# A change to a kernel

A Trainium2 kernel in Tile for eight cores. Each change is traced through the code before it is run; then its result is given, and at the end why.

## The reference

~~~python
import numpy as np
import jax
import jax.numpy as jnp
def _softmax(x, axis=-1):
    return jax.nn.softmax(x, axis=axis)
def _gelu(x):
    return jax.nn.gelu(x, approximate=True)
def _silu(x):
    return jax.nn.silu(x)
def _sigmoid(x):
    return jax.nn.sigmoid(x)
def _layernorm(x, axis=-1, eps=1e-05):
    m = jnp.mean(x, axis=axis, keepdims=True)
    v = jnp.var(x, axis=axis, keepdims=True)
    return (x - m) / jnp.sqrt(v + eps)
def _scatter_add(tgt, idx, src, axis=0):
    return tgt.at[idx].add(src)
def _segment_sum(src, seg, n):
    return jax.ops.segment_sum(src, seg, n)
kernel_name = 'mk_adaln_d1_jaxref_r4_58890e'
def setup_float32(seed: int=0):
    np.random.seed(seed)
    _w = jnp.asarray
    def _L0_attn_setup():
        import jax, jax.numpy as jnp
        import numpy as np
        B, T, EMB, HEADS = (4, 512, 256, 16)
        CHUNK = EMB // HEADS
        key = jax.random.key(0)
        kx, kq, kk, kv, ku = jax.random.split(key, 5)
        s = CHUNK ** (-0.5)
        return {'x': jax.random.normal(kx, (B, T, EMB), jnp.float32), 'Wq': jax.random.normal(kq, (CHUNK, CHUNK), jnp.float32) * s, 'Wk': jax.random.normal(kk, (CHUNK, CHUNK), jnp.float32) * s, 'Wv': jax.random.normal(kv, (CHUNK, CHUNK), jnp.float32) * s, 'Wu': jax.random.normal(ku, (EMB, EMB), jnp.float32) * EMB ** (-0.5), 'bu': jnp.zeros((EMB,), jnp.float32)}
    _L0_attn_in = _L0_attn_setup()
    def _L0_ffn_setup():
        import jax, jax.numpy as jnp
        import numpy as np
        E = 16
        K = 4
        NG = 4
        TG = 2
        SCALE = 2.5
        NORM_TOPK = True
        H = 256
        I = 128
        SH_I = I * 2
        B, S = (2, 512)
        key = jax.random.key(0)
        ks = jax.random.split(key, 9)
        def w(k, shape, fan_in):
            return jax.random.normal(k, shape, jnp.float32) * (1.0 / np.sqrt(fan_in))
        return {'hidden_states': jax.random.normal(ks[0], (B, S, H), jnp.float32), 'gate_w': w(ks[1], (E, H), H), 'gate_bias': jnp.zeros((E,), jnp.float32), 'Wg': w(ks[2], (E, I, H), H), 'Wu': w(ks[3], (E, I, H), H), 'Wd': w(ks[4], (E, H, I), I), 'Ws_g': w(ks[5], (SH_I, H), H), 'Ws_u': w(ks[6], (SH_I, H), H), 'Ws_d': w(ks[7], (H, SH_I), SH_I)}
    _L0_ffn_in = _L0_ffn_setup()
    _L0_c = _w((lambda *s: np.random.randn(*s).astype(np.float32) * 0.05)(1, 256))
    _L0_wmod = _w((lambda *s: np.random.randn(*s).astype(np.float32) * 0.05)(256, 6 * 256) * 256 ** (-0.5))
    _d = {'L0_attn_x': _L0_attn_in['x'], 'L0_attn_Wq': _L0_attn_in['Wq'], 'L0_attn_Wk': _L0_attn_in['Wk'], 'L0_attn_Wv': _L0_attn_in['Wv'], 'L0_attn_Wu': _L0_attn_in['Wu'], 'L0_attn_bu': _L0_attn_in['bu'], 'L0_ffn_gate_w': _L0_ffn_in['gate_w'], 'L0_ffn_gate_bias': _L0_ffn_in['gate_bias'], 'L0_ffn_Wg': _L0_ffn_in['Wg'], 'L0_ffn_Wu': _L0_ffn_in['Wu'], 'L0_ffn_Wd': _L0_ffn_in['Wd'], 'L0_ffn_Ws_g': _L0_ffn_in['Ws_g'], 'L0_ffn_Ws_u': _L0_ffn_in['Ws_u'], 'L0_ffn_Ws_d': _L0_ffn_in['Ws_d'], 'L0_c': _L0_c, 'L0_wmod': _L0_wmod}
    _x0 = _d['L0_attn_x']
    _d['L0_attn_x'] = jax.random.normal(jax.random.fold_in(jax.random.key(0), 1), (1, 4096, 256), dtype=_x0.dtype)
    del _x0
    return _d
def reference_float32(L0_attn_x, L0_attn_Wq, L0_attn_Wk, L0_attn_Wv, L0_attn_Wu, L0_attn_bu, L0_ffn_gate_w, L0_ffn_gate_bias, L0_ffn_Wg, L0_ffn_Wu, L0_ffn_Wd, L0_ffn_Ws_g, L0_ffn_Ws_u, L0_ffn_Ws_d, L0_c, L0_wmod):
    def _L0_attn_ref(x, Wq, Wk, Wv, Wu, bu):
        import jax, jax.numpy as jnp
        import numpy as np
        B, T, EMB, HEADS = (4, 512, 256, 16)
        CHUNK = EMB // HEADS
        b, t, d = x.shape
        h = HEADS
        c = d // h
        xh = x.reshape(b, t, h, c)
        scale = d ** (-0.25)
        q = jnp.einsum('bthc,oc->btho', xh, Wq) * scale
        k = jnp.einsum('bthc,oc->btho', xh, Wk) * scale
        v = jnp.einsum('bthc,oc->btho', xh, Wv)
        scores = jnp.einsum('bihc,bjhc->bhij', q, k)
        i = jnp.arange(t)[:, None]
        j = jnp.arange(t)[None, :]
        scores = jnp.where(j > i, -jnp.inf, scores)
        attn = jax.nn.softmax(scores, axis=-1)
        y = jnp.einsum('bhij,bjhc->bihc', attn, v).reshape(b, t, d)
        return y @ Wu.T + bu
    def _L0_ffn_ref(hidden_states, gate_w, gate_bias, Wg, Wu, Wd, Ws_g, Ws_u, Ws_d):
        import jax, jax.numpy as jnp
        import numpy as np
        E = 16
        K = 4
        NG = 4
        TG = 2
        SCALE = 2.5
        NORM_TOPK = True
        H = 256
        I = 128
        SH_I = I * 2
        B, S = (2, 512)
        x = hidden_states
        b, s, h = x.shape
        n = b * s
        xf = x.reshape(n, h)
        logits = xf @ gate_w.T
        scores = jax.nn.sigmoid(logits)
        sfc = scores + gate_bias
        epg = E // NG
        grp = sfc.reshape(n, NG, epg)
        g_scores = jax.lax.top_k(grp, 2)[0].sum(-1)
        _, gidx = jax.lax.top_k(g_scores, TG)
        gmask = jax.nn.one_hot(gidx, NG, dtype=sfc.dtype).sum(1)
        emask = jnp.repeat(gmask, epg, axis=1)
        masked = jnp.where(emask > 0, sfc, -jnp.inf)
        _, topk_idx = jax.lax.top_k(masked, K)
        topk_w = jnp.take_along_axis(scores, topk_idx, axis=1)
        if K > 1 and NORM_TOPK:
            topk_w = topk_w / (topk_w.sum(-1, keepdims=True) + 1e-20)
        topk_w = topk_w * SCALE
        cw = (jax.nn.one_hot(topk_idx, E, dtype=topk_w.dtype) * topk_w[..., None]).sum(1)
        hg = jnp.einsum('nh,eih->nei', xf, Wg)
        hu = jnp.einsum('nh,eih->nei', xf, Wu)
        act = jax.nn.silu(hg) * hu
        y = jnp.einsum('nei,ne,ehi->nh', act, cw, Wd)
        shared = jax.nn.silu(xf @ Ws_g.T) * (xf @ Ws_u.T) @ Ws_d.T
        y = y + shared
        return (x + y.reshape(b, s, h)).astype(hidden_states.dtype)
    x = L0_attn_x
    mod = (_silu(L0_c) @ L0_wmod).reshape(L0_c.shape[0], 6, 1, -1)
    sa, ca, ga, sb, cb, gb = (mod[:, 0], mod[:, 1], mod[:, 2], mod[:, 3], mod[:, 4], mod[:, 5])
    ga = (2 * (ga >= 0) - 1) * jnp.maximum(jnp.abs(ga), 0.25)
    gb = (2 * (gb >= 0) - 1) * jnp.maximum(jnp.abs(gb), 0.25)
    h = _layernorm(x, axis=-1) * (1 + ca) + sa
    x = x + ga * _L0_attn_ref(h, L0_attn_Wq, L0_attn_Wk, L0_attn_Wv, L0_attn_Wu, L0_attn_bu)
    h = _layernorm(x, axis=-1) * (1 + cb) + sb
    x = x + gb * _L0_ffn_ref(h, L0_ffn_gate_w, L0_ffn_gate_bias, L0_ffn_Wg, L0_ffn_Wu, L0_ffn_Wd, L0_ffn_Ws_g, L0_ffn_Ws_u, L0_ffn_Ws_d)
    return x
_drawn_inputs = setup_float32
def setup_float32(seed=0):
    import zlib
    import numpy as np
    out = dict(_drawn_inputs(seed))
    spreads = {'L0_attn_bu': (0.0, 0.1), 'L0_ffn_gate_bias': (0.0, 0.1)}
    factors = {}
    for name, (base, spread) in spreads.items():
        noise = np.random.default_rng([zlib.crc32(name.encode()), seed]).standard_normal(out[name].shape)
        drawn = base * np.exp(spread * noise) if base else spread * noise
        out[name] = jnp.asarray(drawn.astype(out[name].dtype))
    for name, factor in factors.items():
        out[name] = (out[name] * factor).astype(out[name].dtype)
    return out
def setup_inputs():
    return {k: jnp.asarray(v).astype(jnp.bfloat16) for k, v in setup_float32(0).items()}
def reference(**inputs):
    out = reference_float32(**{k: v.astype(jnp.float32) for k, v in inputs.items()})
    return jax.tree.map(lambda v: v.astype(jnp.bfloat16), out)
~~~

## The kernel

This version passes the check below. Parts that the changes do not touch are left out, as marked.

~~~python
from contextlib import ExitStack
import numpy as np
import ml_dtypes
from concourse import mybir, bass
from concourse.libnrt import (
    PhysicalAddress,
    get_dma_mask_from_physical,
    logical_to_physical_core_id,
)
ACT = mybir.ActivationFunctionType
ALU = mybir.AluOpType
AX = mybir.AxisListType
F32 = mybir.dt.float32
BF = mybir.dt.bfloat16
# ... lines 15 to 17 left out
T, D, H, C = 4096, 256, 16, 16
NB = 32
NQ = 512
# ... lines 21 to 26 stand in the diff
    ident = np.eye(128, dtype=np.float32)
    bm = np.zeros((128, 8, 32), np.float32)
    for p in range(128):
# ... lines 30 to 34 left out
    sel = np.zeros((128, 16, 128), np.float32)
    for e in range(16):
        sel[e, e, :] = 1.0
# ... lines 38 to 54 left out
def kernel(tc, ins, outs):
    nc = tc.nc
    V, S, G, P, SP = nc.vector, nc.scalar, nc.gpsimd, nc.tensor, nc.sync
# ... lines 58 to 62 left out
    def bc(ap, shape):
        return ap.to_broadcast(shape)
    with (
        tc.sbuf_pool(name="cst", bufs=1) as cst,
        tc.sbuf_pool(name="wk", bufs=2) as wk,
        tc.sbuf_pool(name="wst", bufs=24) as wst,
        tc.sbuf_pool(name="wks", bufs=3) as wks,
        tc.sbuf_pool(name="w1", bufs=1) as w1,
        tc.sbuf_pool(name="qpool", bufs=8) as qpool,
        tc.sbuf_pool(name="hpool", bufs=1) as hpool,
        tc.sbuf_pool(name="natp", bufs=1) as natp,
    ):
# ... lines 75 to 77 left out
        def tile_x():
            return psx.tile([128, 512], F32, name="side")
        def tile_v():
            return psv.tile([128, 512], F32, name="pv")
# ... lines 82 to 86 left out
        where = {}
# ... lines 88 to 91 left out
        region.enter_context(tc.manual_schedule(engines=ALL))
        if True:
# ... lines 94 to 108 left out
            xq = cst.tile([128, 4, D], BF, name="xq")
# ... lines 110 to 123 left out
            cw = cst.tile([128, 512 + 2048], BF, name="cw")
            S.dma_start(out=cw[:, 0:512], in_=cb_d[:, 0:512])
            ident = cw[:, 0:128]
            bm = cw[:, 128:384]
            rep = cw[:, 384:512]
            sel = cw[:, 512:2560].rearrange("p (e m) -> p e m", e=16)
# ... lines 130 to 166 left out
            def ln_chain(st, n, want_nb=False):
                def nt():
                    return wst.tile([128, 12], F32, name="ln")[:, 0:n]
                R = {}
                d, v, sm_, w, y, yk, t = (nt() for _ in range(7))
                R["mean"], R["r"] = nt(), nt()
                fs = [
                    lambda: V.tensor_tensor(out=d, in0=st[:, :, 1], in1=st[:, :, 4], op=ALU.subtract),
                    lambda: V.tensor_tensor(out=v, in0=st[:, :, 2], in1=st[:, :, 5], op=ALU.add),
                    lambda: V.scalar_tensor_tensor(out=d, in0=d, scalar=64.0, in1=d, op0=ALU.mult, op1=ALU.mult),
                    lambda: V.tensor_tensor(out=sm_, in0=st[:, :, 1], in1=st[:, :, 4], op=ALU.add),
                    lambda: V.scalar_tensor_tensor(out=w, in0=d, scalar=256 * 1e-5, in1=v, op0=ALU.add, op1=ALU.add),
                    lambda: V.tensor_scalar(out=R["mean"], in0=sm_, scalar1=0.5, scalar2=None, op0=ALU.mult),
                    lambda: V.tensor_scalar(
                        out=y.bitcast(I32), in0=w.bitcast(I32), scalar1=-0.5, scalar2=1597463007.0, op0=ALU.mult, op1=ALU.add),
                    lambda: V.tensor_tensor(out=t, in0=y, in1=y, op=ALU.mult),
                    lambda: V.tensor_scalar(out=yk, in0=y, scalar1=-5.0, scalar2=None, op0=ALU.mult),
                    lambda: V.tensor_tensor(out=w, in0=t, in1=w, op=ALU.mult),
                    lambda: V.scalar_tensor_tensor(out=t, in0=w, scalar=-4.2, in1=w, op0=ALU.add, op1=ALU.mult),
                    lambda: V.scalar_tensor_tensor(out=t, in0=t, scalar=7.0, in1=w, op0=ALU.add, op1=ALU.mult),
                    lambda: V.scalar_tensor_tensor(out=R["r"], in0=t, scalar=-7.0, in1=yk, op0=ALU.add, op1=ALU.mult),
                ]
                if want_nb:
                    R["nb"] = nt()
                    fs.append(lambda: V.scalar_tensor_tensor(
                        out=R["nb"], in0=sm_, scalar=-0.5, in1=R["r"], op0=ALU.mult, op1=ALU.mult))
                return fs, R
# ... lines 194 to 208 left out
            st = wk.tile([128, 12, 6], F32, name="st_k")
# ... lines 210 to 229 left out
            mcol = cst.tile([128, 8], F32, name="mcol")
# ... lines 231 to 248 left out
            zt = ztp[:].bitcast(BF)
            zqT = hpool.tile([128, 2, NQ], BF, name="hT")
# ... lines 251 to 259 left out
            for j in range(1, 3):
                S.activation(
                    out=VP[1][:, j, :, 0:16], in_=xp[1][j].rearrange("p (h c) -> p h c", h=16), func=ACT.Identity,
                    scale=rq[:, 5 + j : 6 + j], bias=R0["nb"][:, 5 + j : 6 + j])
# ... lines 264 to 276 left out
            Q = [qpool.tile([128, NQ], BF, name="Q") for _ in range(4)]
# ... lines 278 to 291 left out
            def prep_lists(bi):
                cols = [(pi, j) for pi in batches[bi] for j in range(len(pieces[pi]))]
                n = len(cols)
                stt = wk.tile([128, 12, 6], F32, name="st_k")
# ... lines 296 to 300 left out
                for c, (pi, j) in enumerate(cols):
                    def f(c=c, pi=pi, j=j):
                        last = j == len(pieces[pi]) - 1
                        v_write(pi, j, R["r"][:, c : c + 1], R["mean"][:, c : c + 1])
                        if last:
                            k_dma(pi)
                            ready.add(pi)
# ... lines 308 to 344 left out
            wdT = cst.tile([128, 18, D], BF, name="wdT")
            gwT = cst.tile([128, 2, 16], BF, name="gwT")
# ... lines 347 to 363 left out
            gbI = cst.tile([128, 2, D], BF, name="gbI")
            wuv = cst.tile([128, 4, D], BF, name="wuv")
# ... lines 366 to 380 left out
            def mm_rv():
# ... lines 382 to 384 left out
                for j in range(4):
                    for k in range(2):
                        c0 = 768 + 128 * j
# ... lines 388 to 416 left out
                pm = held["wuv"] = tile_x()
# ... lines 418 to 421 left out
                V.tensor_tensor(out=wuv[:, g, :], in0=held.pop("wuv")[:, 0:256], in1=gaB[:], op=ALU.mult)
# ... lines 423 to 432 left out
            tri = cst.tile([128, 2, 4, 4], F32, name="tri")
            gbh = cst.tile([128, 16], F32, name="gbh")
# ... lines 435 to 449 left out
            q1 = w1.tile([128, 1], F32, name="q1")
# ... lines 451 to 459 left out
            def ev_flag():
                V.tensor_scalar(out=flag[:], in0=held.pop("f")[0:1, 0:1], scalar1=0.5, scalar2=None, op0=ALU.is_gt)
            def guard_load():
                flags.append(nc.values_load(
                    flag[0:1, 0:1], min_val=0, max_val=1,
                    skip_runtime_bounds_check_because="a comparison wrote 0 or 1, and only a branch reads it"))
            def gb_diag():
                router_consts()
                V.memset(gbI[:], 0.0)
                for k in range(2):
                    V.tensor_tensor(out=gbI[:, k, k * 128 : (k + 1) * 128], in0=ident, in1=gbB[:, k * 128 : (k + 1) * 128], op=ALU.mult)
            def fold_wd(j):
# ... lines 472 to 511 stand in the diff
                    while us and us[0] == (off, j0 + n):
                        us.pop(0)
                        n += 1
                    ap = pt[:, j0 : j0 + n, off : off + 16]
                    mk = bc(mask[:].unsqueeze(1), [128, n, 16])
                    if shifted:
                        V.scalar_tensor_tensor(out=ap, in0=ap, scalar=3e38, in1=mk, op0=ALU.min, op1=ALU.mult)
                    else:
# ... lines 520 to 544 stand in the diff
                side.setdefault(ci, []).append(f)
            at(5, late_loads)
            def pair(ci, mm, ev, *a):
                at(ci, lambda: mm(*a))
                at(ci + 1, ev)
# ... lines 550 to 552 left out
            n1 = nch
            pair(n1 + 1, lambda: mm_mod("ga", 512, 256), lambda: clampg(gaB, held.pop("ga")[:, 0:256]))
            at(n1 + 3, lambda: zq_write(1))
# ... lines 556 to 563 left out
            at(n2 + 1, guard_cmp)
            pair(n2 + 3, mm_flag, ev_flag)
            at(n2 + 6, guard_load)
            at(n2 + 2, gb_diag)
            for j in range(9):
                at(n2 + 4 + j, lambda j=j: fold_wd(j))
            def alloc_recv():
                rv_ = cst.tile([128, 32, D], BF, name="XR")
                recv.extend(rv_[:, 8 * t : 8 * t + 8, :] for t in range(4))
            def clear_recv(t):
                V.memset(recv[t].rearrange("p r d -> p (r d)").bitcast(F32), 0.0)
            recv = []
# ... lines 576 to 591 stand in the diff
                    if next(prep, "end") == "end":
                        prepping = False
                        weight_transposes()
                for f in side.get(ci, []):
                    f()
# ... lines 597 to 781 stand in the diff
                tc.psum_pool(name="psb2", bufs=1) as psb,
                tc.sbuf_pool(name="ppt2", bufs=6) as ppt,
            ):
                nmask = natp.tile([128, 1024], F32, name="nmask")[:]
                nmb = cst.tile([128, 2, 1536], BF, name="wmod")[:, 0, 0:1024]
                SP.dma_start(out=nmb, in_=nm_d[bass.ds(pid, 1)].rearrange("o p m -> (o p) m"))
                V.tensor_scalar(out=nmask, in0=nmb, scalar1=-1.0, scalar2=1e30, op0=ALU.add, op1=ALU.mult)
                for g in range(4):
                    for t in range(4):
                        neg = natp.tile([128, 128], BF, name="neg")
                        V.memset(neg[:], 0.0)
                        for hh in range(4):
                            mx = natp.tile([128, 8], F32, name="mx")
                            for i in range(2 * t + 2):
                                sn = psv.tile([128, 512], F32, name="pv")
                                for c in range(4):
                                    pi, jj = where[4 * i + c]
                                    P.matmul(
                                        sn[:, 128 * c : 128 * c + 128],
                                        lhsT=Q[g][32 * hh : 32 * hh + 17, 128 * t : 128 * t + 128],
                                        rhs=KT[pi][32 * hh : 32 * hh + 17, jj, g, :],
                                        start=True, stop=True, tile_position=(32 * hh, 0), skip_group_check=True)
                                if i < 2 * t:
                                    V.tensor_reduce(out=mx[:, i : i + 1], in_=sn[:], axis=AX.X, op=ALU.max)
                                else:
                                    sm_ = wk.tile([128, 16, 32], F32, name="ot")[:].rearrange("p a b -> p (a b)")
                                    j = i - 2 * t
                                    V.tensor_tensor(out=sm_, in0=sn[:], in1=nmask[:, 512 * j : 512 * j + 512], op=ALU.add)
                                    V.tensor_reduce(out=mx[:, i : i + 1], in_=sm_, axis=AX.X, op=ALU.max)
                            m1 = natp.tile([128, 1], F32, name="m1")
                            V.tensor_reduce(out=m1[:], in_=mx[:, 0 : 2 * t + 2], axis=AX.X, op=ALU.max)
                            V.tensor_scalar(out=neg[:, 32 * hh + 16 : 32 * hh + 17], in0=m1[:], scalar1=-1.0, scalar2=None, op0=ALU.mult)
# ... lines 814 to 828 stand in the diff
                rank = arm.logical % 8
                base = arm.logical - rank
                dst = logical_to_physical_core_id(base, arm.node_id_4)
                if rank == 0:
# ... lines 833 to 837 left out
                    for t in range(4):
                        G.tensor_copy(out=recv[t][:, 0, :], in_=fin[t][:])
                        cc.wait_inc(cc.sems[t], total, acquire=[recv[t]])
                else:
                    pa_ = PhysicalAddress.from_phys(dst, node_id=arm.node_id_4)
                    for t in range(4):
                        cc.remote_dma(
                            recv[t][:, rank, :], fin[t][:], remote_sem=cc.sems[t], pid=pa_.pnc, routing_id=pa_.rid,
# ... lines 846 to 849 left out
~~~

## The check

Each version is built for the chip and then run in the instruction-level simulator with its race detector on. The run must end, and the outputs must be finite and agree with the reference within bounds. A version can fail by a data race, a semaphore race, a deadlock, NaN or inf, wrong values, a read of memory that it has not written, or a refusal by the build. The simulator fills memory that was never written with NaN and refuses most reads of bytes that still belong to an earlier tile. Tile gives a tile its slot at its first write; tiles of one tag take their slots in the order in which the code first writes them, while other ready work may be reordered; a deadlock over slots is found when the kernel is built.

## Change 1, to the kernel above

~~~diff
--- before.py
+++ after.py
@@ -21,6 +21,7 @@
 E = 16
 I = 128
 Q_SAFE = 1.05
+STEPS = 3
 def input_shard_spec():
     return {}
 def _consts():
@@ -472,40 +473,62 @@
                 V.tensor_tensor(
                     out=wdT[:, 2 * j : 2 * j + 2, :], in0=wdT[:, 2 * j : 2 * j + 2, :],
                     in1=bc(gbB[:].unsqueeze(1), [128, 2, D]), op=ALU.mult)
-            def width(bk):
-                return NQ - 16 * bk
-            slots = [[0]] + [[bk, 32 - bk] for bk in range(15, 0, -1)]
-            banks = [[(0, s[0], hh)] + [(width(s[0]), bk, hh) for bk in s[1:]] for s in slots for hh in range(4)]
-            halves = [[(0, 16, hh)] for hh in range(4)]
-            gch = [banks[0:3], banks[3:6], banks[6:8] + halves[0:1], halves[1:4]]
-            gch += [banks[i : i + 3] for i in range(8, 62, 3)] + [banks[62:64]]
-            chunks = [(g, ch) for g in range(4) for ch in gch]
-            nch = len(gch)
+            def bank_of(hh, bks, q0, q1):
+                us, off = [], 0
+                for bk in bks:
+                    c0 = max(16 * bk, q0)
+                    us.append((off, c0, q1 - c0, bk, hh))
+                    off += q1 - c0
+                return us
+            def size(bank):
+                return bank[-1][0] + bank[-1][2]
+            def banks_of(lists, q0, q1):
+                return [bank_of(hh, bks, q0, q1) for bks in lists for hh in range(4)]
+            full = banks_of([[0]] + [[bk, 32 - bk] for bk in range(15, 0, -1)], 0, NQ)
+            half = banks_of([[16]], 0, NQ)
+            whole = [full[0:3], full[3:6], full[6:8] + half[0:1], half[1:4]]
+            whole += [full[i : i + 3] for i in range(8, 62, 3)] + [full[62:64]]
+            lo = banks_of([[0, 1, 15], [2, 14, 3, 13], [4, 12, 5, 11], [6, 10, 7, 9]], 0, 256)
+            lo_s = banks_of([[8]], 0, 256)
+            lower = [lo[i : i + 3] for i in range(0, 12, 3)] + [lo[12:14] + lo_s[0:1], lo[14:16] + lo_s[1:2], lo_s[2:4]]
+            hi = banks_of(
+                [[bk, bk + 1] for bk in range(0, 16, 2)]
+                + [[16, 17, 31], [18, 30, 19, 29], [20, 28, 21, 27], [22, 26, 23, 25]], 256, NQ)
+            hi_s = banks_of([[24]], 256, NQ)
+            upper = [hi[i : i + 3] for i in range(0, 45, 3)]
+            upper += [hi[45:47] + hi_s[0:1], hi[47:48] + hi_s[1:2], hi_s[2:4]]
+            parts = [(g, 0, NQ, whole) for g in range(3)] + [(3, 0, 256, lower), (3, 256, NQ, upper)]
+            chunks, first = [], []
+            for pa_i, (g, _, _, chs) in enumerate(parts):
+                first.append(len(chunks))
+                chunks += [(g, ch, pa_i) for ch in chs]
+            first.append(len(chunks))
+            nch = len(whole)
             def units(ch):
-                return [(j, *bk[u]) for u in range(2) for j, bk in enumerate(ch) if u < len(bk)]
+                return [(j, *bk[u]) for u in range(4) for j, bk in enumerate(ch) if u < len(bk)]
             def emit_qk(ci):
-                g, ch = chunks[ci]
+                g, ch, _ = chunks[ci]
                 sc = tile_s(ci)
-                for j, off, bk, hh in units(ch):
+                for j, off, c0, w, bk, hh in units(ch):
                     pi, jj = where[bk]
                     P.matmul(
-                        sc[:, j, off : off + width(bk)],
+                        sc[:, j, off : off + w],
                         lhsT=KT[pi][32 * hh : 32 * hh + 17, jj, g, :],
-                        rhs=Q[g][32 * hh : 32 * hh + 17, 16 * bk : NQ],
+                        rhs=Q[g][32 * hh : 32 * hh + 17, c0 : c0 + w],
                         start=True, stop=True, tile_position=(32 * hh, 0), skip_group_check=True,
                     )
                 return sc
             def emit_exp(ci, sc, shifted=False):
-                g, ch = chunks[ci]
+                g, ch, _ = chunks[ci]
                 pt = ppt.tile([128, 3, 512], BF, name="pt")
-                ws = [bk[-1][0] + width(bk[-1][1]) for bk in ch]
+                ws = [size(bank) for bank in ch]
                 if len(set(ws)) == 1:
                     S.activation(out=pt[:, 0 : len(ch), 0 : ws[0]], in_=sc[:, 0 : len(ch), 0 : ws[0]], func=ACT.Exp)
                 else:
                     assert set(ws[:-1]) == {NQ}
                     a_, b_ = (v[:].rearrange("p a b -> p (a b)")[:, 0 : sum(ws)] for v in (pt, sc))
                     S.activation(out=a_, in_=b_, func=ACT.Exp)
-                us = [(off, j) for j, off, _, _ in units(ch)]
+                us = [(off, j) for j, off, c0, _, bk, _ in units(ch) if c0 == 16 * bk]
                 while us:
                     off, j0 = us.pop(0)
                     n = 1
@@ -520,25 +543,27 @@
                         G.tensor_tensor(out=ap, in0=ap, in1=mk, op=ALU.mult)
                 return pt
             def emit_pv(ci, pt, acc):
-                g, ch = chunks[ci]
-                last = ci % nch == nch - 1
-                for j, off, bk, hh in units(ch):
+                g, ch, part = chunks[ci]
+                last = ci == first[part + 1] - 1
+                for j, off, c0, w, bk, hh in units(ch):
                     pi, jj = where[bk]
                     P.matmul(
-                        acc[32 * hh : 32 * hh + 32, 16 * bk : NQ],
+                        acc[32 * hh : 32 * hh + 32, c0 : c0 + w],
                         lhsT=VP[pi][:, jj, 4 * g + hh, :],
-                        rhs=pt[:, j, off : off + width(bk)],
+                        rhs=pt[:, j, off : off + w],
                         start=(bk == 0), stop=last, tile_position=(0, 32 * hh), skip_group_check=True,
                     )
             On = [qpool.tile([128, NQ], BF, name="Q") for _ in range(4)]
-            def finish_group(acc, on):
-                ot = wk.tile([128, 16, 32], F32, name="ot")
-                V.transpose(ot[:].rearrange("p a b -> p (a b)"), acc[:])
-                rl = wk.tile([128, 16, 1], F32, name="rl")
-                V.reciprocal(out=rl[:], in_=ot[:, :, 16:17])
-                om = wk.tile([128, 16, 32], BF, name="om")
-                V.tensor_tensor(out=om[:], in0=ot[:], in1=bc(rl[:], [128, 16, 32]), op=ALU.mult)
-                V.transpose(on[:], om[:].rearrange("p a b -> p (a b)"))
+            def finish_part(acc, part):
+                g, q0, q1, _ = parts[part]
+                n = (q1 - q0) // 32
+                ot = wk.tile([128, 16, 32], F32, name="ot")[:, 0:n, :]
+                V.transpose(ot.rearrange("p a b -> p (a b)"), acc[:, q0:q1])
+                rl = wk.tile([128, 16, 1], F32, name="rl")[:, 0:n, :]
+                V.reciprocal(out=rl, in_=ot[:, :, 16:17])
+                om = wk.tile([128, 16, 32], BF, name="om")[:, 0:n, :]
+                V.tensor_tensor(out=om, in0=ot, in1=bc(rl, [128, n, 32]), op=ALU.mult)
+                V.transpose(On[g][:, q0:q1], om.rearrange("p a b -> p (a b)"))
             NCH = len(chunks)
             side = {}
             def at(ci, f):
@@ -576,16 +601,144 @@
             at(3 * nch, alloc_recv)
             for t in range(4):
                 at(3 * nch + 2 + 2 * t, lambda t=t: clear_recv(t))
+            x1 = cst.tile([128, 4, D], F32, name="x1")
+            hT = hpool.tile([128, 2, NQ], BF, name="hT")
+            cwT = w1.tile([16, NQ], BF, name="cwT")
+            def run(n, it):
+                for _ in range(n):
+                    if next(it, "end") == "end":
+                        return
+            def before_experts(h, bank):
+                q0 = 256 * h
+                ts = (2 * h, 2 * h + 1)
+                ap = bank()
+                for i, t in enumerate(ts):
+                    P.matmul(ap[:, 256 * i : 256 * i + 256], lhsT=ident, rhs=xq[:, t, :], start=True, stop=False, skip_group_check=True)
+                    for g in range(4):
+                        P.matmul(ap[:, 256 * i : 256 * i + 256], lhsT=On[g][:, t * 128 : (t + 1) * 128], rhs=wuv[:, g, :], start=False, stop=(g == 3), skip_group_check=True)
+                yield "pe"
+                st2 = wk.tile([128, 12, 6], F32, name="st_k")
+                for i in range(2):
+                    V.bn_stats(out=st2[:, i, :], in_=ap[:, 256 * i : 256 * i + 256])
+                yield
+                fs, R2 = ln_chain(st2[:, 0:2, :], 2)
+                for i, f in enumerate(fs):
+                    f()
+                    if i % 3 == 2:
+                        yield
+                z2 = []
+                for i in range(2):
+                    z = wk.tile([128, D], BF, name="z2")
+                    V.tensor_scalar(out=z[:], in0=ap[:, 256 * i : 256 * i + 256], scalar1=R2["mean"][:, i : i + 1], scalar2=R2["r"][:, i : i + 1], op0=ALU.subtract, op1=ALU.mult)
+                    z2.append(z)
+                    yield
+                for i, t in enumerate(ts):
+                    V.tensor_copy(out=x1[:, t, :], in_=ap[:, 256 * i : 256 * i + 256])
+                    yield
+                zt = bank()[:].bitcast(BF)
+                for k in range(2):
+                    for i in range(2):
+                        P.transpose(zt[:, 256 * k + 128 * i : 256 * k + 128 * i + 128], z2[i][:, k * 128 : (k + 1) * 128], ident)
+                yield "pe"
+                for k in range(2):
+                    V.tensor_scalar(out=hT[:, k, q0 : q0 + 256], in0=zt[:, 256 * k : 256 * k + 256], scalar1=mcol[:, 6 + k : 7 + k], scalar2=mcol[:, 4 + k : 5 + k], op0=ALU.mult, op1=ALU.add)
+                    yield
+                lg = bank()
+                for i, t in enumerate(ts):
+                    for k in range(2):
+                        P.matmul(lg[:, i * 16 : i * 16 + 16], lhsT=hT[:, k, t * 128 : (t + 1) * 128], rhs=gwT[:, k, :], start=(k == 0), stop=(k == 1), skip_group_check=True)
+                yield "pe"
+                th4 = wk.tile([128, 2, 16], F32, name="th4")
+                S.activation(out=th4[:], in_=lg[:, 0:32].rearrange("p (t e) -> p t e", t=2), func=ACT.Tanh, scale=0.5)
+                yield "act"
+                sf = wk.tile([128, 2, 16], F32, name="sf")
+                V.scalar_tensor_tensor(out=sf[:], in0=th4[:], scalar=0.5, in1=bc(gbh[:].unsqueeze(1), [128, 2, 16]), op0=ALU.mult, op1=ALU.add)
+                sg = wk.tile([128, 2, 16], F32, name="sg")
+                V.tensor_scalar(out=sg[:], in0=th4[:], scalar1=0.5, scalar2=0.5, op0=ALU.mult, op1=ALU.add)
+                yield
+                s4 = sf[:].rearrange("p t (g a b) -> p (t g) a b", g=4, a=2)
+                t1 = wk.tile([128, 8, 2], F32, name="t1")
+                t2 = wk.tile([128, 8, 2], F32, name="t2")
+                g1 = wk.tile([128, 8], F32, name="g1")
+                g2 = wk.tile([128, 8], F32, name="g2")
+                g3 = wk.tile([128, 8], F32, name="g3")
+                V.tensor_tensor(out=t1[:], in0=s4[:, :, :, 0], in1=s4[:, :, :, 1], op=ALU.max)
+                V.tensor_tensor(out=t2[:], in0=s4[:, :, :, 0], in1=s4[:, :, :, 1], op=ALU.min)
+                yield
+                V.tensor_tensor(out=g1[:], in0=t1[:, :, 0], in1=t1[:, :, 1], op=ALU.max)
+                V.tensor_tensor(out=g2[:], in0=t1[:, :, 0], in1=t1[:, :, 1], op=ALU.min)
+                V.tensor_tensor(out=g3[:], in0=t2[:, :, 0], in1=t2[:, :, 1], op=ALU.max)
+                yield
+                V.tensor_tensor(out=g2[:], in0=g2[:], in1=g3[:], op=ALU.max)
+                V.tensor_tensor(out=g1[:], in0=g1[:], in1=g2[:], op=ALU.add)
+                yield
+                ca_ = wk.tile([128, 8, 4], F32, name="ca_")
+                cb_ = wk.tile([128, 8, 4], F32, name="cb_")
+                gi = g1[:].rearrange("p (t g) -> p t g", t=2)
+                for t in range(2):
+                    a_i = bc(gi[:, t : t + 1, :], [128, 4, 4])
+                    a_j = bc(gi[:, t, :].unsqueeze(2), [128, 4, 4])
+                    V.tensor_tensor(out=ca_[:, 4 * t : 4 * t + 4, :], in0=a_i, in1=a_j, op=ALU.is_ge)
+                    V.tensor_tensor(out=cb_[:, 4 * t : 4 * t + 4, :], in0=a_i, in1=a_j, op=ALU.is_gt)
+                    yield
+                cm = wk.tile([128, 8, 8], F32, name="cm")
+                for j, c_ in enumerate((ca_, cb_)):
+                    V.tensor_tensor(out=cm[:, :, 4 * j : 4 * j + 4].rearrange("p (t j) i -> p t j i", t=2), in0=c_[:].rearrange("p (t j) i -> p t j i", t=2),
+                                    in1=bc(tri[:, j].unsqueeze(1), [128, 2, 4, 4]), op=ALU.mult)
+                yield
+                rk = wk.tile([128, 8, 1], F32, name="rk")
+                V.tensor_reduce(out=rk[:], in_=cm[:], axis=AX.X, op=ALU.add)
+                yield
+                pen = wk.tile([128, 8, 1], F32, name="pen")
+                V.tensor_scalar(out=pen[:], in0=rk[:], scalar1=1.5, scalar2=-1e30, op0=ALU.is_gt, op1=ALU.mult)
+                mf = wk.tile([128, 2, 16], F32, name="mf")
+                V.tensor_tensor(
+                    out=mf[:].rearrange("p t (g a) -> p (t g) a", g=4), in0=sf[:].rearrange("p t (g a) -> p (t g) a", g=4),
+                    in1=bc(pen[:], [128, 8, 4]), op=ALU.add)
+                yield
+                cwt = wk.tile([128, 2, 16], F32, name="cwt")
+                top = wk.tile([128, 2, 8], F32, name="top")
+                mr = wk.tile([128, 2, 16], F32, name="mr")
+                for t in range(2):
+                    V.max(out=top[:, t, :], in_=mf[:, t, :])
+                yield
+                V.memset(top[:, :, 4:8], 3e30)
+                yield
+                for t in range(2):
+                    V.match_replace(out=mr[:, t, :], in_to_replace=top[:, t, :], in_values=mf[:, t, :], imm_value=2e30)
+                yield
+                V.scalar_tensor_tensor(out=cwt[:], in0=mr[:], scalar=1e30, in1=sg[:], op0=ALU.is_gt, op1=ALU.mult)
+                sm = wk.tile([128, 2, 1], F32, name="sm")
+                yield
+                V.tensor_reduce(out=sm[:], in_=cwt[:], axis=AX.X, op=ALU.add)
+                yield
+                V.tensor_scalar(out=sm[:], in0=sm[:], scalar1=1e-20, scalar2=None, op0=ALU.add)
+                yield
+                V.reciprocal(out=sm[:], in_=sm[:])
+                yield
+                cwb = wk.tile([128, 2, 16], BF, name="cwb")
+                V.scalar_tensor_tensor(out=cwb[:], in0=cwt[:], scalar=2.5, in1=bc(sm[:], [128, 2, 16]), op0=ALU.mult, op1=ALU.mult)
+                yield "cw"
+                cp = bank()[:].bitcast(BF)
+                for i in range(2):
+                    P.transpose(cp[0:16, i * 128 : (i + 1) * 128], cwb[:, i, :], ident)
+                yield "pe"
+                V.tensor_copy(out=cwT[:, q0 : q0 + 256], in_=cp[0:16, 0:256])
+            early = before_experts(0, tile_x)
+            f4 = first[4]
+            plan = {2: 1, 3: 2, 4: 2, 5: 2, 6: 3, 8: 1, 9: 2, 10: 1, 11: 1, 12: 4, 13: 4, 14: 4, 15: 4, 16: 4}
+            for d, n in plan.items():
+                at(f4 + d, lambda n=n: run(n, early))
             scs = {0: emit_qk(0), 1: emit_qk(1)}
             acc = None
             prepping = True
             for ci in range(NCH):
-                if ci % nch == 0:
+                if ci in first:
                     acc = tile_v()
                 pt = emit_exp(ci, scs.pop(ci))
                 n_ = 0
                 while prepping:
-                    need = {where[u[2]][0] for c in chunks[ci : ci + 5] for u in units(c[1])}
+                    need = {where[u[4]][0] for c in chunks[ci : ci + 5] for u in units(c[1])}
                     if n_ >= 4 and need <= ready:
                         break
                     n_ += 1
@@ -597,185 +750,88 @@
                 if ci + 2 < NCH:
                     scs[ci + 2] = emit_qk(ci + 2)
                 emit_pv(ci, pt, acc)
-                if ci % nch == nch - 1:
-                    finish_group(acc, On[ci // nch])
+                if ci + 1 in first:
+                    finish_part(acc, chunks[ci][2])
+            run(99, early)
             psab_es.close()
             region.close()
         fin = [cst.tile([128, D], BF, name=f"fin{t}") for t in range(4)]
-        def tail():
+        def tail(rest_of_early):
+            es = ExitStack()
+            pyb = es.enter_context(tc.psum_pool(name="pyb", bufs=1))
+            pz = es.enter_context(tc.psum_pool(name="pz", bufs=2))
+            ph = es.enter_context(tc.psum_pool(name="ph", bufs=4))
+            ats = es.enter_context(tc.sbuf_pool(name="ats", bufs=1)).tile([128, 18, NQ], BF, name="ats")
+            def bank():
+                return pz.tile([128, 512], F32, name="zb")
             S.activation(out=warm[:], in_=warm[:], func=ACT.Silu)
-            ta_es = ExitStack()
-            pta = ta_es.enter_context(tc.psum_pool(name="pta", bufs=1))
-            x1 = cst.tile([128, 4, D], F32, name="x1")
-            st2 = wk.tile([128, 12, 6], F32, name="st_k")
-            ap_ = [pta.tile([128, 512], F32, name=f"ap{t}")[:, 0:256] for t in range(4)]
-            for t in range(4):
-                P.matmul(ap_[t], lhsT=ident, rhs=xq[:, t, :], start=True, stop=False)
-                for g in range(3):
-                    P.matmul(ap_[t], lhsT=On[g][:, t * 128 : (t + 1) * 128], rhs=wuv[:, g, :], start=False, stop=False)
-            for t in range(4):
-                P.matmul(ap_[t], lhsT=On[3][:, t * 128 : (t + 1) * 128], rhs=wuv[:, 3, :], start=False, stop=True)
-                V.bn_stats(out=st2[:, t, :], in_=ap_[t])
-            fs, R2 = ln_chain(st2[:, 0:4, :], 4, want_nb=True)
-            for f in fs:
-                f()
-            hT = hpool.tile([128, 2, NQ], BF, name="hT")
-            zt2 = [pta.tile([128, 1024], BF, name=f"zt{k}") for k in range(2)]
-            z2 = []
-            for t in range(4):
-                z = cst.tile([128, D], BF, name=f"z2{t}")
-                if t % 2 == 0:
-                    V.tensor_scalar(out=z[:], in0=ap_[t], scalar1=R2["mean"][:, t : t + 1], scalar2=R2["r"][:, t : t + 1], op0=ALU.subtract, op1=ALU.mult)
-                else:
-                    S.activation(out=z[:], in_=ap_[t], func=ACT.Identity, scale=R2["r"][:, t : t + 1], bias=R2["nb"][:, t : t + 1])
-                z2.append(z)
-            for k in range(2):
-                for t in (0, 2, 1, 3):
-                    P.transpose(zt2[k][:, t * 128 : (t + 1) * 128], z2[t][:, k * 128 : (k + 1) * 128], ident)
-            V.tensor_scalar(out=hT[:, 0, :], in0=zt2[0][:, 0:512], scalar1=mcol[:, 6:7], scalar2=mcol[:, 4:5], op0=ALU.mult, op1=ALU.add)
-            S.activation(out=hT[:, 1, :], in_=zt2[1][:, 0:512], func=ACT.Identity, scale=mcol[:, 7:8], bias=mcol[:, 5:6])
-            for t in range(4):
-                S.copy(out=x1[:, t, :], in_=ap_[t])
-            ta_es.close()
-            tb_es = ExitStack()
-            py = tb_es.enter_context(tc.psum_pool(name="py", bufs=1))
-            ph = tb_es.enter_context(tc.psum_pool(name="ph", bufs=3))
-            def hgu(e):
-                hp = ph.tile([128, 2, 512], F32, name="hp")
+            rest_of_early(bank)
+            ys = [tile_v(), pyb.tile([128, 512], F32, name="yb")]
+            order = [16, 17] + list(range(16))
+            cws, done = {}, {}
+            def hgu(h, e):
+                hp = ph.tile([128, 2, 256], F32, name="hp")
                 for j, w in enumerate((wgT, wuT)):
                     for k in range(2):
-                        P.matmul(hp[:, j, :], lhsT=w[:, k, e, :], rhs=hT[:, k, :], start=(k == 0), stop=(k == 1))
+                        P.matmul(hp[:, j, :], lhsT=w[:, k, e, :], rhs=hT[:, k, 256 * h : 256 * h + 256], start=(k == 0), stop=(k == 1), skip_group_check=True)
                 return hp
-            def silu(hp):
-                sl = wks.tile([128, NQ], BF, name="sl")
+            def cw_pair(h, e):
+                hp = ph.tile([128, 2, 256], F32, name="hp")
+                for j in range(2):
+                    P.matmul(hp[:, j, :], lhsT=sel[0:16, e + j, :], rhs=cwT[:, 256 * h : 256 * h + 256], start=True, stop=True, skip_group_check=True)
+                cf = wk.tile([128, 2, 256], BF, name="cwf")
+                S.copy(out=cf[:], in_=hp[:])
+                for j in range(2):
+                    cws[h, e + j] = cf[:, j, :]
+            def act_of(h, e, hp):
+                i = order.index(e)
+                a = ats[:, i, 256 * h : 256 * h + 256]
+                sl = wks.tile([128, 256], BF, name="sl")
                 S.activation(out=sl[:], in_=hp[:, 0, :], func=ACT.Silu)
-                return sl
-            lg = tile_v()
-            for t in range(4):
-                for k in range(2):
-                    P.matmul(lg[:, t * 16 : t * 16 + 16], lhsT=hT[:, k, t * 128 : (t + 1) * 128], rhs=gwT[:, k, :], start=(k == 0), stop=(k == 1), skip_group_check=True)
-            th4 = wk.tile([128, 4, 16], F32, name="th4")
-            S.activation(out=th4[:], in_=lg[:, 0:64].rearrange("p (t e) -> p t e", t=4), func=ACT.Tanh, scale=0.5)
-            early = [16, 17, 0]
-            hps = {e: hgu(e) for e in early}
-            sls = {e: silu(hps[e]) for e in early}
-            sf = wk.tile([128, 4, 16], F32, name="sf")
-            V.scalar_tensor_tensor(out=sf[:], in0=th4[:], scalar=0.5, in1=bc(gbh[:].unsqueeze(1), [128, 4, 16]), op0=ALU.mult, op1=ALU.add)
-            sg = wk.tile([128, 4, 16], F32, name="sg")
-            V.tensor_scalar(out=sg[:], in0=th4[:], scalar1=0.5, scalar2=0.5, op0=ALU.mult, op1=ALU.add)
-            s4 = sf[:].rearrange("p t (g a b) -> p (t g) a b", g=4, a=2)
-            t1 = wk.tile([128, 16, 2], F32, name="t1")
-            t2 = wk.tile([128, 16, 2], F32, name="t2")
-            g1 = wk.tile([128, 16], F32, name="g1")
-            g2 = wk.tile([128, 16], F32, name="g2")
-            g3 = wk.tile([128, 16], F32, name="g3")
-            V.tensor_tensor(out=t1[:], in0=s4[:, :, :, 0], in1=s4[:, :, :, 1], op=ALU.max)
-            V.tensor_tensor(out=t2[:], in0=s4[:, :, :, 0], in1=s4[:, :, :, 1], op=ALU.min)
-            V.tensor_tensor(out=g1[:], in0=t1[:, :, 0], in1=t1[:, :, 1], op=ALU.max)
-            V.tensor_tensor(out=g2[:], in0=t1[:, :, 0], in1=t1[:, :, 1], op=ALU.min)
-            V.tensor_tensor(out=g3[:], in0=t2[:, :, 0], in1=t2[:, :, 1], op=ALU.max)
-            V.tensor_tensor(out=g2[:], in0=g2[:], in1=g3[:], op=ALU.max)
-            V.tensor_tensor(out=g1[:], in0=g1[:], in1=g2[:], op=ALU.add)
-            ca_ = wk.tile([128, 16, 4], F32, name="ca_")
-            cb_ = wk.tile([128, 16, 4], F32, name="cb_")
-            gi = g1[:].rearrange("p (t g) -> p t g", t=4)
-            for t in range(4):
-                a_i = bc(gi[:, t : t + 1, :], [128, 4, 4])
-                a_j = bc(gi[:, t, :].unsqueeze(2), [128, 4, 4])
-                V.tensor_tensor(out=ca_[:, 4 * t : 4 * t + 4, :], in0=a_i, in1=a_j, op=ALU.is_ge)
-                V.tensor_tensor(out=cb_[:, 4 * t : 4 * t + 4, :], in0=a_i, in1=a_j, op=ALU.is_gt)
-            cm = wk.tile([128, 16, 8], F32, name="cm")
-            V.tensor_tensor(out=cm[:, :, 0:4].rearrange("p (t j) i -> p t j i", t=4), in0=ca_[:].rearrange("p (t j) i -> p t j i", t=4),
-                            in1=bc(tri[:, 0].unsqueeze(1), [128, 4, 4, 4]), op=ALU.mult)
-            V.tensor_tensor(out=cm[:, :, 4:8].rearrange("p (t j) i -> p t j i", t=4), in0=cb_[:].rearrange("p (t j) i -> p t j i", t=4),
-                            in1=bc(tri[:, 1].unsqueeze(1), [128, 4, 4, 4]), op=ALU.mult)
-            rk = wk.tile([128, 16, 1], F32, name="rk")
-            V.tensor_reduce(out=rk[:], in_=cm[:], axis=AX.X, op=ALU.add)
-            pen = wk.tile([128, 16, 1], F32, name="pen")
-            V.tensor_scalar(out=pen[:], in0=rk[:], scalar1=1.5, scalar2=-1e30, op0=ALU.is_gt, op1=ALU.mult)
-            mf = wk.tile([128, 4, 16], F32, name="mf")
-            V.tensor_tensor(
-                out=mf[:].rearrange("p t (g a) -> p (t g) a", g=4), in0=sf[:].rearrange("p t (g a) -> p (t g) a", g=4),
-                in1=bc(pen[:], [128, 16, 4]), op=ALU.add)
-            cwt = wk.tile([128, 4, 16], F32, name="cwt")
-            top = wk.tile([128, 4, 8], F32, name="top")
-            mr = wk.tile([128, 4, 16], F32, name="mr")
-            for t in range(4):
-                V.max(out=top[:, t, :], in_=mf[:, t, :])
-            V.memset(top[:, :, 4:8], 3e30)
-            for t in range(4):
-                V.match_replace(out=mr[:, t, :], in_to_replace=top[:, t, :], in_values=mf[:, t, :], imm_value=2e30)
-            V.scalar_tensor_tensor(out=cwt[:], in0=mr[:], scalar=1e30, in1=sg[:], op0=ALU.is_gt, op1=ALU.mult)
-            sm = wk.tile([128, 4, 1], F32, name="sm")
-            V.tensor_reduce(out=sm[:], in_=cwt[:], axis=AX.X, op=ALU.add)
-            V.tensor_scalar(out=sm[:], in0=sm[:], scalar1=1e-20, scalar2=None, op0=ALU.add)
-            V.reciprocal(out=sm[:], in_=sm[:])
-            cwb = wk.tile([128, 4, 16], BF, name="cwb")
-            V.scalar_tensor_tensor(out=cwb[:], in0=cwt[:], scalar=2.5, in1=bc(sm[:], [128, 4, 16]), op0=ALU.mult, op1=ALU.mult)
-            cwT_ps = py.tile([128, 512], F32, name="yp")[:].bitcast(BF)
-            for t in range(4):
-                P.transpose(cwT_ps[0:16, t * 128 : (t + 1) * 128], cwb[:, t, :], ident)
-            cwT = w1.tile([16, NQ], BF, name="cwT")
-            V.tensor_copy(out=cwT[:], in_=cwT_ps[0:16, 0:512])
-            def down_h(yp, t, first):
-                for k in range(2):
-                    P.matmul(yp, lhsT=hT[:, k, t * 128 : (t + 1) * 128], rhs=gbI[:, k, :], start=(first and k == 0), stop=False, skip_group_check=True)
-            def down(yp, t, e, a, last):
-                P.matmul(yp, lhsT=a[:, t * 128 : (t + 1) * 128], rhs=wdT[:, e, :], start=False, stop=last, skip_group_check=True)
-            def final(yp, t):
-                V.tensor_tensor(out=fin[t][:], in0=yp, in1=x1[:, t, :], op=ALU.add)
-            ats = tb_es.enter_context(tc.sbuf_pool(name="ats", bufs=1)).tile([128, 18, NQ], BF, name="ats")
-            acts, cwf = [], {}
-            pend = []
-            def cw_pair(e):
-                hp = ph.tile([128, 2, 512], F32, name="hp")
-                for j in range(2):
-                    P.matmul(hp[:, j, :], lhsT=sel[0:16, e + j, :], rhs=cwT[:], start=True, stop=True)
-                cf = wk.tile([128, 2, NQ], BF, name="cwf")
-                S.copy(out=cf[:], in_=hp[:])
-                cwf[e], cwf[e + 1] = cf[:, 0, :], cf[:, 1, :]
-            def act_of(e, hp, sl):
-                i = len(acts)
-                a = ats[:, i, :]
                 if e < 16:
-                    tt = wk.tile([128, NQ], BF, name="tt")
+                    tt = wks.tile([128, 256], BF, name="tt")
                     V.tensor_tensor(out=tt[:], in0=hp[:, 1, :], in1=sl[:], op=ALU.mult)
-                    V.tensor_tensor(out=a, in0=tt[:], in1=cwf[e], op=ALU.mult)
+                    (G if h == 0 else V).tensor_tensor(out=a, in0=tt[:], in1=cws[h, e], op=ALU.mult)
                 else:
                     V.tensor_tensor(out=a, in0=hp[:, 1, :], in1=sl[:], op=ALU.mult)
-                acts.append((e, a))
-                pend.append((e, a))
-            def down_step():
-                for t in range(2):
-                    down(yp01[t], t, *pend[0], False)
-                pend.pop(0)
-            act_of(16, hps[16], sls[16])
-            act_of(17, hps[17], sls[17])
-            cw_pair(0)
-            act_of(0, hps[0], sls[0])
-            yp01 = [tile_v()[:, 0:256], py.tile([128, 512], F32, name="yp")[:, 0:256]]
-            for e in range(1, 16):
-                hp = hgu(e)
-                sl = silu(hp)
-                if e == 1:
+                done[h, e] = a
+            def down_h(h):
+                for i in range(2):
+                    for k in range(2):
+                        t = 2 * h + i
+                        P.matmul(ys[h][:, 256 * i : 256 * i + 256], lhsT=hT[:, k, t * 128 : (t + 1) * 128], rhs=gbI[:, k, :], start=(i == 0 and k == 0), stop=False, skip_group_check=True)
+            def down(h, e, ii=(0, 1)):
+                for i in ii:
+                    P.matmul(ys[h][:, 256 * i : 256 * i + 256], lhsT=done[h, e][:, 128 * i : 128 * i + 128], rhs=wdT[:, e, :], start=False, stop=(e == 15), skip_group_check=True)
+            def final(t):
+                V.tensor_tensor(out=fin[t][:], in0=ys[t // 2][:, 256 * (t % 2) : 256 * (t % 2) + 256], in1=x1[:, t, :], op=ALU.add)
+            late = before_experts(1, bank)
+            LAG = 3
+            work = [(h, e) for h in range(2) for e in order]
+            for i, (h, e) in enumerate(work):
+                if i == 2:
+                    run(1, late)
+                if h == 0 and e < 16 and e % 2 == 0 or h == 1 and e < 16 and e % 2 == 0:
+                    if h == 1 and e == 0:
+                        run(99, late)
+                    cw_pair(h, e)
+                hp = hgu(h, e)
+                if e == 17:
+                    down_h(h)
+                if i >= LAG:
+                    down(*work[i - LAG])
+                act_of(h, e, hp)
+                if h == 0 and i >= 2:
+                    run(STEPS, late)
+                if i == 18 + LAG - 1:
                     for t in range(2):
-                        down_h(yp01[t], t, True)
-                if e % 2 == 1 and e < 15:
-                    cw_pair(e + 1)
-                down_step()
-                act_of(e, hp, sl)
-            for i, (e, a) in enumerate(pend):
-                for t in range(2):
-                    down(yp01[t], t, e, a, i == len(pend) - 1)
-            for t in range(2):
-                final(yp01[t], t)
-            for t in range(2, 4):
-                yp = ph.tile([128, 2, 512], F32, name="hp")[:, 0, 0:256]
-                down_h(yp, t, True)
-                for i, (e, a) in enumerate(acts):
-                    down(yp, t, e, a, i == 17)
-                final(yp, t)
-            tb_es.close()
+                        final(t)
+            for w in work[-LAG:-1]:
+                down(*w)
+            for i in range(2):
+                down(1, 15, (i,))
+                final(2 + i)
+            es.close()
         with tc.If(flags[0] > 0, preferred_fallthrough_block=False) as cmp:
             with (
                 tc.psum_pool(name="psa2", bufs=1) as psa,
@@ -814,15 +870,17 @@
                         tp = psv.tile([128, 512], F32, name="pv")[:].bitcast(BF)
                         P.transpose(tp[:, 0:128], neg[:], ident)
                         V.tensor_tensor(out=Q[g][:, 128 * t : 128 * t + 128], in0=tp[:, 0:128], in1=Q[g][:, 128 * t : 128 * t + 128], op=ALU.add)
-                    acc_ = tile_v()
-                    for ci in range(g * nch, (g + 1) * nch):
-                        emit_pv(ci, emit_exp(ci, emit_qk(ci), True), acc_)
-                    finish_group(acc_, On[g])
+                    for part, pr in enumerate(parts):
+                        if pr[0] == g:
+                            acc_ = tile_v()
+                            for ci in range(first[part], first[part + 1]):
+                                emit_pv(ci, emit_exp(ci, emit_qk(ci), True), acc_)
+                            finish_part(acc_, part)
             with tc.manual_schedule(engines=ALL):
-                tail()
+                tail(lambda bank: run(99, before_experts(0, bank)))
         with cmp.Else():
             with tc.manual_schedule(engines=ALL):
-                tail()
+                tail(lambda bank: None)
         att_es.close()
         with tc.collective(replica_groups=[list(range(8))], shared_outs=recv, sems=4) as cc:
             for arm in tc.SwitchCoreId([POOL]):
~~~

### Trace

1. The diff in order.
 - `STEPS = 3` is new.
 - `slots/banks/gch` become `bank_of`, `whole`, `lower`, `upper`, `parts`, `chunks`, `first`. This touches score banks, `pt` offsets and `acc` columns.
 - `units`, `emit_qk`, `emit_exp` and `emit_pv` take six-field units.
 - `finish_group` becomes `finish_part` on column ranges of `acc` and `On`.
 - `x1`, `hT`, `cwT` move into the region, with generator `before_experts` (tags `st_k`, `z2`, `th4`, ... and banks from `tile_x`) and `plan`.
 - The tail has new PSUM pools `pyb`, `pz`, `ph`, half-width expert tiles, `ys`, a GpSimd multiply and the `late` interleave.
 - The recovery branch loops over parts and redoes the first half.

2. Do the new banks fill exactly 512 columns? `lo`: [0,1,15] gives 256+240+16=512; [2,14,3,13] gives 224+32+208+48=512; [4,12,5,11] gives 192+64+176+80; [6,10,7,9] gives 160+96+144+112; `[8]` gives 128. `hi`: [0,1] gives 256+256; [16,17,31] gives 256+240+16; [18,30,19,29] gives 224+32+208+48; `[24]` gives 128. Blocks 0..15 appear once in `lo`/`lo_s`, and 0..31 once in `hi`/`hi_s`. In `lower` and `upper` the mixed chunks are 512,512,128 (twice in `lower`, once in `upper`) and 512,128, so `assert set(ws[:-1]) == {NQ}` holds for them and the flat Exp reads only written columns.

3. Chunk counts: `whole` is 4+18+1=23. `lower` is 4+3=7, and `upper` is 15+3=18. So `first` is [0,23,46,69,76,94] and NCH is 94. `where[u[4]]` indexes bk in (j, off, c0, w, bk, hh), which is right.

4. Mask: the diagonal is selected by `c0 == 16 * bk`. In `upper`, bk 16..31 give c0=16bk, and bk 0..15 give 256, which is never 16bk there. In `lower` all sixteen match. Blocks wholly below the diagonal are left unmasked, as causality needs.

5. Does `start=(bk == 0)` still cover every accumulated column? In part 3, bk 0 comes first per hh and writes columns 0..255. Chunk 69 runs u=0 for hh 0..2 before u=1, and hh 3 starts in chunk 70 before any other unit of that quadrant. Part 4 is a new `tile_v()`, with bk 0 writing 256..511. `finish_part` reads only `acc[:, q0:q1]`, so the unwritten half is never read. Each score bank holds one hh, so no two row tiles share a bank, the case that the Trainium skill's PSUM page warns of.

6. `finish_part`: n is 16 or 8, and `ot`, `rl`, `om` are sliced to n. The transposes work on 32×32 blocks, and 256 is a multiple of 32. `On[3][:, 0:256]` is written after chunk 75.

7. Early generator against its inputs: f4 is 76, and the first step runs at chunk 78, after `On[3]`'s first half. It reads `On[g]` at t=0,1, which is columns 0..255. The writers of `gwT`, `wuv` and `mcol` are partly in lines left out; the visible side work at n1 is around chunk 23, and `gb_diag` (which calls `router_consts` for `tri`/`gbh`) sits at n2+2 with n2 hidden. Nothing printed puts them after chunk 78.

8. Does `hT` clash with `zqT`, which has the same name in `hpool` with one buffer? Its first write is around chunk 85. The visible `zq_write(1)` is at chunk 26, and queries are consumed by QK from `Q`, not `zqT`. The slot wait therefore points backwards in program order.

9. Counting yields: 1 after the matmuls, 1 after stats, 4 in the 13-step chain, 2 for z, 2 for x1, 1 transposes, 2 hT, 1 logits, 1 tanh, then 18 to the last "pe": 33 in all. `plan` sums to 1+2+2+2+3+1+2+1+1+4·5=35, so the early half finishes by chunk 92, and `run(99, early)` is spare. `side` bank reuse: `ap` has its last read in the x1 copies (step 10), before `zt` is taken (step 11), so one slot suffices.

10. Tail PSUM: pyb 1 + pz 2 + ph 4 = 7 banks. `ph` tiles are 2×256×4 = 2 KiB, one bank each. The old tail used py 1 + ph 6 = 7 beside the same `psv`, so the total is unchanged.

11. Two groups per `hp` bank: j=0 finishes both k before j=1's start clears bits, and only bits are cleared, so j=0's data survives. The same holds for `ap` and `lg`. In `ys`, only `i == 0 and k == 0` starts; i=1's first matmul finds clear bits and overwrites. That matches the accumulation rule of the Trainium skill's PSUM page.

12. Bank collisions: Silu reads `hp[:, 0]`, and VectorE reads `hp[:, 1]` in the same bank, where formerly the two were in separate banks. VectorE needs `sl`, so it follows the Silu. At the end `final(2)` reads `ys[1]` while `down(1, 15, (1,))` writes the other columns of that bank. Tile serialises two engines on one bank of a tensor, so this costs time only.

13. Expert loop by hand: i=0 is (0,16), i=1 is (0,17) with `down_h(0)`, and i=2 emits `run(1, late)` and `cw_pair(0, 0)`, reading `cwT[:, 0:256]` from the early half. i=3 does down of (0,16), after `down_h`. `late` advances 1+16·3=49 steps by i=17, above 33, so `hT[:, :, 256:]` and `cwT`'s second half exist before `hgu(1, 16)` at i=18 and `cw_pair(1, 0)` at i=20. At i=20 down(0,15) runs, then final(0), final(1). The loop ends with down of work[32]; work[33], work[34] and then (1,15) follow, so all 36 are covered.

14. Could the in-order queues deadlock? `cwf` has two slots: the pair at e+4 waits for the multiplies of e+1, issued earlier. `pz` alternates ap, zt, lg, cp, each released by earlier-issued reads. `z2` and `st_k` wait on earlier uses. PE waits for a `ph` slot point at Silu, copies or VectorE ops already emitted. No wait points forward.

15. GpSimd's new operands `tt`, `cws`, `ats` are all SBUF, so the PSUM ban does not apply. VectorE reads at most one PSUM tensor in each new op. Tanh and Exp share a table set.

16. Space: `z2` leaves `cst` (2 KiB) for `wk` (1 KiB), `cwf` and `sl` halve, and router tiles halve. `x1` is an older `cst` tile. SBUF need shrinks.

17. Recovery: `parts` for each g are rerun, and the first half is redone through `bank`, overwriting `x1`, `hT`, `cwT`. `Else` keeps the early results.

18. Every suspicion closes on printed lines. The riskiest new access is `hgu(1, 16)` reading the second half of `hT`, closed by `run(STEPS, late)` giving 49 steps before i=18. What remains is hidden timing of the side work at n2 and shared names. The forecast is a pass.

Verdict before the run: it passes the check (chance of passing: 80 in 100).

### Result

The version passed the check.

## Why change 1 passed

A near version gave wrong values:

~~~text
AssertionError: relative error 1.655961e-01 > 2e-2
assert 0.1655960777518137 < 0.02
~~~

From that version to this one:

~~~diff
--- before.py
+++ after.py
@@ -800,5 +800,5 @@
                     for k in range(2):
                         t = 2 * h + i
-                        P.matmul(ys[h][:, 256 * i : 256 * i + 256], lhsT=hT[:, k, t * 128 : (t + 1) * 128], rhs=gbI[:, k, :], start=(k == 0), stop=False, skip_group_check=True)
+                        P.matmul(ys[h][:, 256 * i : 256 * i + 256], lhsT=hT[:, k, t * 128 : (t + 1) * 128], rhs=gbI[:, k, :], start=(i == 0 and k == 0), stop=False, skip_group_check=True)
             def down(h, e, ii=(0, 1)):
                 for i in ii:
~~~

It could most easily have broken in `ys[h]`, where two token tiles now share one PSUM bank: t = 2h in columns 0..255 and t = 2h + 1 in columns 256..511, both on all 128 partitions. The Trainium skill's PSUM page gives the rule: a starting matmul clears the written-bits of its whole 2 KiB bank in every quadrant it writes, not the data, and a later matmul without start overwrites where the bit is clear.

The line `start=(i == 0 and k == 0)` starts once per bank. The two column blocks then behave: i = 0, k = 1 adds; i = 1, k = 0 finds clear bits and overwrites; its k = 1 adds. All bits are set before `down` begins, so every `down` adds.

The near version wrote `start=(k == 0)`. Its start at i = 1 clears the bits of columns 0..255 after `down_h` has finished them, so the first `down(h, 16)` at i = 0 overwrites the `gbI` product. Tiles t = 0 and t = 2 lose their `gb`-scaled `hT` term, while t = 1 and t = 3 keep it. That fits the finite error of 0.1656 against 2e-2. The message names no line, but the versions differ in this one alone.

`ap`, `lg` and `hp` may start per column block because each group ends before the next starts and receives nothing later.

The trace in hindsight. Step 11 decided it: "only `i == 0 and k == 0` starts; i=1's first matmul finds clear bits and overwrites" is the mechanism whose absence broke the near version. Step 18 ranked `hgu(1, 16)` as the riskiest access instead. Its 49 steps recount correctly, against 33 yields plus a 34th call, which comes at i = 12.

No finding of the trace proved false, but step 18's sentence "Every suspicion closes on printed lines" claims too much: step 7 itself says that writers of `gwT`, `wuv` and `mcol` are partly in lines left out.

Steps 7 and 8 rest on left-out lines: where `n2` lies, who fills `gwT`, and the readers of `zqT`. Step 9's `side` slot count is also not printed. The pass settles those doubts for this build and the simulator; no run on a chip is shown.

To carry over. When a change packs two accumulation groups into the same quadrants of one PSUM bank and later matmuls still add to the first, check that only the first matmul issued there has start set; a second start clears the first group's bits, and its next matmul overwrites its sum.
